# A change to a kernel

A Trainium2 kernel in raw Bass. Each change is traced through the code before it is run; then its result is given, and at the end why.

## The inputs

From the reference program:

~~~python
kernel_name = 'mk_conv_attn_hybrid_d4_conv_nchw384_r4_3f19fc'
~~~

The reference program's inputs, by name, type and shape:

~~~text
x: float32 [16, 96, 16, 16]
L0_conv_qkv_w: float32 [288, 96]
L0_conv_proj_w: float32 [96, 96]
L0_conv_proj_b: float32 [96]
L1_conv_Wq: float32 [96, 96]
L1_conv_Wk: float32 [96, 96]
L1_conv_Wv: float32 [96, 96]
L1_conv_head_w: float32 [6, 6]
L1_conv_gamma: float32 [6]
L1_conv_beta: float32 [6]
L1_conv_projW: float32 [96, 96]
L1_conv_projb: float32 [96]
L2_attn_w_attn: float32 [96, 288]
L2_attn_w_proj: float32 [96, 96]
L2_ffn_W1: float32 [384, 96]
L2_ffn_b1: float32 [384]
L2_ffn_W2: float32 [96, 384]
L2_ffn_b2: float32 [96]
L3_attn_qkv_w: float32 [288, 96]
L3_attn_qkv_b: float32 [288]
L3_attn_out_w: float32 [96, 96]
L3_attn_out_b: float32 [96]
L3_ffn_gate_w: float32 [96, 4]
L3_ffn_gate_b: float32 [4]
L3_ffn_w1: float32 [4, 96, 384]
L3_ffn_b1: float32 [4, 384]
L3_ffn_w2: float32 [4, 384, 96]
L3_ffn_b2: float32 [4, 96]
~~~

## The kernel

This version passes the check below. Parts that the changes do not touch are left out, as marked.

~~~python
import numpy as np
from contextlib import ExitStack
import concourse.bass as bass
from concourse import mybir
F32 = mybir.dt.float32
BF16 = mybir.dt.bfloat16
F32R = mybir.dt.float32r
ALU = mybir.AluOpType
ACT = mybir.ActivationFunctionType
AX = mybir.AxisListType
B, C, HH, WW = 16, 96, 16, 16
N = HH * WW
P = 128
NT = B * N // P
TPI = N // P
# ... lines 16 to 21 left out
NJ = HID // P
NG = 5
GI = B // NG
GT = GI * N
# ... lines 26 to 29 left out
START = 1
TR0 = 3
NEG = -1e30
ONE = C
# ... lines 34 to 61 left out
def hybrid_kernel(nc, x_d, w96_d, w128_d, out_d):
    ctx = ExitStack()
    with ctx:
        def sb(name, shape, dt=F32):
            return ctx.enter_context(nc.sbuf_tensor(name, shape, dt))
        sems = {}
        def sg(name):
            if name not in sems:
                sems[name] = ctx.enter_context(nc.semaphore(name))
            return sems[name]
        def own(l, what):
            return sg(f"l1_{what}" if l == 1 else f"causal_{what}")
        def upto(l, what, count):
            return own(l, what), count + (LOOP_ADDS[what] if l == 3 else 0)
        mix_d = nc.dram_tensor("l1_mix", [B, NH, N, HD], F32, kind="Internal").ap()
# ... lines 77 to 79 left out
        xc = sb("xc", [C, B * N])
        xn = sb("xn", [P, (B + 2) * N])
        tok_all = sb("tok", [P, TPI + NT, C])
        tok = tok_all[:, TPI:, :]
# ... lines 84 to 86 left out
        big = sb("big", [P, NJ * NG * GT])
# ... lines 88 to 92 left out
        chmv = sb("chmv", [P, NT, 2])
# ... lines 94 to 100 left out
        nmax = sb("nmax", [P, 2, 2, TPI])
        orec = sb("orec", [P, B + 1, TPI, NH])
        ob = sb("ob", [P, TPI, C])
# ... lines 104 to 111 stand in the diff
        ssq = sb("ssq", [P, 2, NH])
        var = sb("var", [P, 2, NH])
# ... lines 114 to 120 stand in the diff
            return w96[0:rows, a:b]
        def wb(name, rows=P):
            a, b = C128[name]
            return w128[0:rows, a:b]
        ident = wb("ident")
# ... lines 126 to 131 left out
        l0_xt = big[:, 0:NT * C].rearrange("p (t c) -> p t c", c=C)
        l0_bd = big[:, NT * C:NT * C + B * bd_w]
        l0_at = big[0:B * M, NT * C + B * bd_w:NT * C + B * bd_w + B * N]
# ... lines 135 to 141 left out
        s64 = sb("s64", [C, 6, B * M])
        stft = sb("stft", [B * M, C])
# ... lines 144 to 149 stand in the diff
        NS = NE * NJ
        NB = B * N // 512
        w2hl = nc.alloc_sbuf_tensor_at("w2hl", [P, 2, NS * C], F32R, offset=big_at)
        hhl = nc.alloc_sbuf_tensor_at("hhl", [P, 4, 2, 512], F32R, offset=big_at + 2304 * 4)
        gates = big[0:C, 6400:6400 + 4096].rearrange("p (b e t) -> p b e t", b=2, e=NE)
        ytmp = big[0:C, 10496:10496 + 1024].rearrange("p (b t) -> p b t", b=2)
# ... lines 156 to 170 left out
        def _(sp):
            half = B * N // 4
            for i in range(4):
                sp.dma_start(xc[:, i * half:(i + 1) * half], x_d[:, i * half:(i + 1) * half]).then_inc(sg(f"x_loaded{i}"), 16)
            sp.dma_start(w128[:, :], w128_d).then_inc(sg("w128_loaded"), 16)
            sp.dma_start(w96[:, :], w96_d).then_inc(sg("w96_loaded"), 16)
            flat = mix_d.rearrange("i g q d -> (i g q d)").rearrange("(t p c) -> p t c", p=P, c=C)
            def stack(l, n, par):
                sp.wait_ge(*upto(l, "hi", n + 1))
                for t, (hq, hk) in enumerate(((0, 0), (0, 1), (1, 0), (1, 1))):
                    if t == 1:
                        sp.wait_ge(*upto(l, "lo", n + 1))
                    parts = hl[:, par, :, :, :].rearrange("c a h x -> c (a h) x")[:, hq:hk + 3:hk + 2 - hq, :]
                    for hh in range(2):
                        r0 = hh * 4 * HD + t * HD
# ... lines 186 to 207 stand in the diff
                for par in range(2):
                    sp.wait_ge(*upto(l, f"stacked{par}", STK * (B // 2 + 1)))
            def load_gates(t):
                sp.dma_start(gates[:, t % 2], gate_d[:, t * 512:(t + 1) * 512].unsqueeze(0).broadcast_to([C, NE, 512])).then_inc(sg(f"moe_gates{t % 2}"), 16)
            sp.wait_ge(sg("moe_gate_t"), 1)
            sp.dma_start(gate_d.rearrange("e (t k) -> (e t) k", k=P), gate_t).then_inc(sg("moe_gate_stored"), 16)
            sp.wait_ge(sg("moe_gate_stored"), 16)
            load_gates(0)
            load_gates(1)
            for t in range(NB):
                sp.wait_ge(sg("moe_sum"), NE * (t + 1))
                sp.dma_start(out_d[:, t * 512:(t + 1) * 512], xc[:, t * 512:(t + 1) * 512]).then_inc(sg("stored"), 16)
                if t + 2 < NB:
                    load_gates(t + 2)
            sp.wait_ge(sg("stored"), 16 * NB)
        @block.gpsimd
        def _(pool):
            nc.gpsimd.memset(ones[:, :], 1.0).then_inc(sg("ones_set"), 1)
            nc.gpsimd.memset(l0_bd, 0.0).then_inc(sg("bd_zeroed"), 1)
            nc.gpsimd.memset(xn[:, B * N:], 1.0).then_inc(sg("pad_set"), 1)
            pool.wait_ge(sg("pad_set"), 1)
            pool.sem_inc(sg("zeroed"), START)
            for n, t in enumerate((qh[C:P], xn[C:P, 0:B * N], xb[C:P], kh[C:P], oc[C:P], vh[:, :, :, :, :], qk[:, :, :, :, :].bitcast(F32),
                      tok_all[:, 0:TPI, :], on_all[:, 0:TPI, :])):
                pool.wait_ge(sg("zeroed"), START + n)
# ... lines 233 to 239 stand in the diff
            pool.wait_ge(sg("w128_loaded"), 16)
            nc.gpsimd.tensor_copy(identb[:, :], ident).then_inc(sg("bf_consts"), 1)
            nc.gpsimd.tensor_copy(maskb[:, :], wb("mask")).then_inc(sg("bf_consts"), 1)
            pool.wait_ge(sg("pad_set"), 1)
            def stage(l, n, par):
                pool.wait_ge(sg("pad_set"), 1)
                nc.gpsimd.tensor_copy(xb[0:C, par, :], xn[0:C, bass.ds(n * N, N)]).then_inc(own(l, "xb"), 1)
            def mix(l, n, par):
                pool.wait_ge(sg("l1_q_sb"), n + 1)
                for g in range(NH):
                    last = nc.gpsimd.tensor_tensor(qh[0:C, par, g, :], qs[:, :], wa("l1_hw", C)[:, g:g + 1].broadcast_to([C, N]), ALU.mult)
# ... lines 251 to 256 left out
            def square_sums(m):
# ... lines 258 to 264 left out
                link(nc.gpsimd.tensor_scalar(esq[:, :, :], esq[:, :, :], float(N // 2), None, ALU.mult))
                link(nc.gpsimd.tensor_tensor(esq[:, :, :], esq[:, :, :], e[:, :, :, 2], ALU.add))
                link(nc.gpsimd.tensor_tensor(esq[:, :, 0], esq[:, :, 0], esq[:, :, 1], ALU.add))
                link(nc.gpsimd.tensor_tensor(esq[:, :, 0], esq[:, :, 0], rec, ALU.mult))
                link(nc.gpsimd.tensor_tensor(esq[:, :, 0], esq[:, :, 0], rec, ALU.mult))
                nc.gpsimd.tensor_tensor(ssq[:, m % 2, :], esq[:, 0:NH, 0], esq[:, NH:, 0], ALU.add).then_inc(sg("l1_ssq"), 1)
            def scale_outputs(m):
# ... lines 272 to 274 left out
                link(nc.gpsimd.tensor_tensor(rs, rs, wb("l1_gamma"), ALU.mult))
                link(nc.gpsimd.tensor_scalar(add, rs, -1.0 / N, None, ALU.mult))
                link(nc.gpsimd.tensor_tensor(add, add, wb("l1_beta"), ALU.add))
# ... lines 278 to 290 stand in the diff
                if l == 1:
                    pool.wait_ge(sg("l0_res"), 8)
                    nc.gpsimd.memset(et[:, 3:NH], 1.0).then_inc(sg("et_set"), 1)
                for n in range(2):
                    if l != 2:
                        pool.wait_ge(sg(f"l{l}_xn"), n + 1 if l == 1 else 1)
                        stage(l, n, n)
# ... lines 298 to 301 left out
                if l == 3:
                    nc.gpsimd.tensor_copy(w2hl[:, 0, :], wb("f3_w2")).then_inc(sg("f3_w2hi"), 1)
                    pool.wait_ge(sg("f3_w2hi"), 1)
                    nc.gpsimd.tensor_tensor(w2hl[:, 1, :], wb("f3_w2"), w2hl[:, 0, :].bitcast(F32), ALU.subtract).then_inc(sg("f3_w2lo"), 1)
                if l == 1:
                    pool.wait_ge(sg("l1_v_ps"), 1)
                    stage(l, 2, 0)
                    for i in range(B):
# ... lines 310 to 337 stand in the diff
                            pool.wait_ge(*upto(l, "v_ps", i + 1))
                            stage(l, i + 2, par)
                if l == 1:
                    nc.gpsimd.tensor_copy(w1hl[:, 0, :], wa("f3_w1")).then_inc(sg("f3_whi"), 1)
                    pool.wait_ge(sg("f3_whi"), 1)
                    nc.gpsimd.tensor_tensor(w1hl[:, 1, :], wa("f3_w1"), w1hl[:, 0, :].bitcast(F32), ALU.subtract).then_inc(sg("f3_wlo"), 1)
                if l == 3:
                    pool.wait_ge(*upto(l, "et0", START + 3 * B))
                    pool.wait_ge(*upto(l, "et1", START + 3 * B))
                    pool.wait_ge(*upto(l, "added", B + 1 + START))
# ... lines 348 to 365 left out
        def _(act):
            for name in ["l1_et0", "l1_et1", "causal_et1"]:
                act.sem_inc(sg(name), START)
# ... lines 369 to 371 left out
            def norm_tail(name):
                norm_sqrt(name, P, NT)
                act.wait_ge(sg("norm_scale"), TURN[name] // 8 + 1)
                for g in range(9):
                    if g < 8:
                        t = 4 * g + 3
                        nc.scalar.activation(on[:, t, :], tok[:, t, :], ACT.Identity, bias=st[:, 6, t:t + 1],
                                             scale=st[:, 5, t:t + 1]).then_inc(sg("ln_ta"), 1)
                    if g >= 1:
                        act.wait_ge(sg("ln_t_ps"), TURN[name] + g)
                        nc.scalar.activation(xn[0:C, (g - 1) * 512:g * 512], ps[0:C, 4 + (g - 1) % 4, :], ACT.Copy).then_inc(sg("xn_copied"), 1)
            norm_sqrt("gn0", C, B)
            for g in range(8):
                act.wait_ge(sg("l0_xt_ps"), g + 1)
                nc.scalar.activation(l0_xt[:, g * 4:(g + 1) * 4, :], ps[:, 4 + g % 2, 0:4 * C].rearrange("p (t c) -> p t c", c=C),
                                     ACT.Copy).then_inc(sg("l0_xt"), 1)
            act.wait_ge(sg("l0_dve"), L0_DVE["l0_logit"])
            nc.scalar.activation(aff[:, :, :], a0[:, :, :], ACT.Exp, scale=C ** -0.5).then_inc(sg("l0_act"), 1)
            nc.scalar.activation(st[:, 5, :], st[:, 4, :], ACT.Exp, scale=-C ** -0.5).then_inc(sg("l0_act"), 1)
            act.wait_ge(sg("l0_ps"), L0_PS["l0_qkv_ps"])
            nc.scalar.activation(qkv0[:, :, :], ps[0:C, 2, 0:3 * B * M].rearrange("p (a b) -> p a b", a=3), ACT.Copy).then_inc(sg("l0_act"), 1)
            act.wait_ge(sg("l0_dve"), L0_DVE["l0_sc"])
            nc.scalar.activation(pr2[:, :, :, :], pr[:, :, :, :], ACT.Exp, scale=(C // H0) ** -0.5).then_inc(sg("l0_act"), 1)
            act.wait_ge(sg("l0_ps"), L0_PS["l0_proj_ps"])
            nc.scalar.activation(s64[:, 5, :], ps[0:C, 0, 0:B * M], ACT.Identity, bias=wa("l0_pb", C)).then_inc(sg("l0_act"), 1)
            act.wait_ge(sg("l0_ps"), L0_PS["l0_stft_ps"])
            nc.scalar.activation(stft[:, :], ps[0:B * M, 1, 0:C], ACT.Copy).then_inc(sg("l0_act"), 1)
            for g in range(8):
                act.wait_ge(sg("l0_at_ps"), g + 1)
                nc.scalar.activation(l0_at[:, g * 512:(g + 1) * 512], ps[0:B * M, 4 + g % 2, :], ACT.Copy).then_inc(sg("l0_at"), 1)
            def copy_probs(l, k, h, hh):
                w = len(blocks(l)) * P
                act.wait_ge(*upto(l, "tr", TR0 + 2 * k + hh + 1))
                nc.scalar.activation(et[:, h, 0:w], ps[:, 4 + hh, 0:w], ACT.Copy).then_inc(own(l, f"et{hh}"), 1)
# ... lines 406 to 417 left out
            def queries(l, n, par, m=0):
                act.wait_ge(*upto(l, "q_ps", n + 1))
                if l == 1:
                    if not isinstance(n, int) or n > 0:
                        act.wait_ge(sg("l1_qmix"), n)
                    nc.scalar.activation(qs[:, :], ps[0:C, 7, 0:N], ACT.Copy, scale=QS).then_inc(sg("l1_q_sb"), 1)
                    nc.scalar.activation(kh[0:C, par, :], ps[0:C, 7, N:2 * N], ACT.Copy).then_inc(sg("l1_k_sb"), 1)
                else:
                    if not isinstance(n, int) or l == 3:
                        act.wait_ge(*upto(l, f"stacked{par}", m * STK))
                    nc.scalar.activation(hl[:, par, :, 0, :], ps[0:C, 7, :].rearrange("p (a t) -> p a t", a=2), ACT.Copy).then_inc(own(l, "hi"), 1)
            def outputs_to_sbuf(l, i):
                act.wait_ge(*upto(l, "av", i + 2))
                nc.scalar.activation(ots[0:C, :, :], ps[0:C, 6, :].rearrange("p (a t) -> p a t", a=2), ACT.Copy).then_inc(own(l, "ot"), 1)
# ... lines 432 to 458 stand in the diff
                    act.wait_ge(sg("l1_var"), m + 1)
                    rs = sca[:, m % 2, 0, :]
                    nc.scalar.activation(rs, var[:, m % 2, :], ACT.Ln).then_inc(sg("l1_logs"), 1)
                    logs[0] += 1
                    act.wait_ge(sg("l1_logs"), logs[0])
                    nc.scalar.activation(rs, rs, ACT.Exp, scale=-0.5).then_inc(sg("l1_rs"), 1)
            for l in (1, 2, 3):
# ... lines 466 to 473 left out
                if l != 2:
                    queries(l, 0, 0)
                    queries(l, 1, 1)
                if l != 2:
                    exps(l, 0, 0, 0)
                def unit(j, k, i):
                    u, par = j % 3, j // 3
                    if l > 1 and u == 2:
                        outputs_by_channel(l, i - 1)
                    if l > 1 or k + 1 < 3 * B:
# ... lines 484 to 497 stand in the diff
                        copy_probs(l, k, 2 * u, 0)
                    if l == 1 or u != 0:
                        copy_probs(l, k, 2 * u + 1, 1)
                    if l == 1 and u == 1:
                        inverse_root(i)
# ... lines 503 to 509 left out
                            unit(j, it * 6 + j, it * 2 + j // 3)
                outputs_to_sbuf(l, B - 1)
# ... lines 512 to 525 stand in the diff
                        n = HID // NG
                        nc.scalar.activation(wa("f2_w1", C)[:, g * n:(g + 1) * n], wa("f2_w1", C)[:, g * n:(g + 1) * n], ACT.Sign,
                                             bias=s64[:, 1, g:g + 1]).then_inc(sg("f2_w1s"), 1)
                    for g in range(NG):
                        n = C // NG
                        v = wb("f2_w2").rearrange("p (j o) -> p j o", j=NJ)[:, :, g * n:(g + 1) * n]
                        nc.scalar.activation(v, v, ACT.Sign, bias=amax[:, 3, g:g + 1]).then_inc(sg("f2_w2s"), 1)
                    norm_tail("lnf2")
                    act.sem_inc(sg("f2_y1"), 6)
                    for step in F2_ACT:
                        g = int(step[1])
                        if step[0] == "c":
                            for b in range(2):
                                for j in range(NJ):
                                    act.wait_ge(sg("f2_y1_ps"), g * 6 + (b * NJ + j + 1))
                                    nc.scalar.activation(y1[:, j, g * GT + b * (GT // 2):g * GT + (b + 1) * (GT // 2)], ps[:, b * NJ + j, 0:GT // 2],
                                                         ACT.Copy).then_inc(sg("f2_y1"), 1)
# ... lines 543 to 545 left out
            for g in range(8):
                act.wait_ge(sg("xres_ps"), g + 1)
                nc.scalar.activation(xc[:, g * 512:(g + 1) * 512], ps[0:C, g % 4, :], ACT.Copy).then_inc(sg("xres"), 1)
            norm_tail("lnf3")
            def split_high(t):
                if t >= 2:
                    act.wait_ge(sg("moe_h_ps"), NS * (t - 1))
                nc.scalar.activation(xhl[:, t % 2, 0, :], xn[:, t * 512:(t + 1) * 512], ACT.Copy).then_inc(sg("moe_xhi"), 1)
# ... lines 554 to 559 left out
            nc.scalar.activation(gate[:, 1, :, :], gate[:, 0, :, :], ACT.Exp).then_inc(sg("f3_gexp"), 1)
# ... lines 561 to 571 left out
        def _(pe):
            for name in ["l1_tr", "causal_tr"]:
                pe.sem_inc(sg(name), TR0)
            mm = nc.tensor.matmul
            def group_sums(name):
                pe.wait_ge(sg("gn_mv"), NORM[name])
                mm(ps[0:C, 0, 0:B], wb("avg3", C), chmv[0:C, 0:B, 0], start=True, stop=True).then_inc(sg("gn_mg"), 1)
                pe.wait_ge(sg("gn_e"), NORM[name])
                mm(ps[0:C, 0, B:2 * B], wb("avg3", C), st[0:C, 1, 0:B], start=True, stop=True).then_inc(sg("gn_vg"), 1)
# ... lines 581 to 601 left out
                    last = nc.tensor.transpose(ps[:, 4 + g % 2, t * C:(t + 1) * C], xn[0:C, a:a + P], wb("ident", C)[:, 0:C])
# ... lines 603 to 625 left out
            mm(ps[0:C, 0, 0:B * M], wa("l0_p", C), s64[:, 4, :], start=True, stop=True).then_inc(sg("l0_ps"), 1)
            pe.wait_ge(sg("l0_act"), L0_ACT["l0_stf2"])
            nc.tensor.transpose(ps[0:B * M, 1, 0:C], s64[:, 5, :], wb("ident", C)[:, 0:C]).then_inc(sg("l0_ps"), 1)
# ... lines 629 to 636 left out
            for g in range(8):
# ... lines 638 to 640 left out
                mm(ps[0:C, 2 + g % 2, :], stft[:, :], l0_at[:, g * 512:(g + 1) * 512], start=True, stop=True).then_inc(sg("l0_out_ps"), 1)
# ... lines 642 to 660 left out
            def project_qk(l, n, par):
                pe.wait_ge(*upto(l, "xb", n + 1))
                if not isinstance(n, int) or n >= 2:
                    pe.wait_ge(*upto(l, "v_sb", n - 1))
                    parts_ready(l, n - 1)
                mm(ps[0:C, 7, 0:N], wa(f"l{l}_q"), xb[:, par, :], start=True, stop=True)
                mm(ps[0:C, 7, N:2 * N], wa(f"l{l}_k"), xb[:, par, :], start=True, stop=True).then_inc(own(l, "q_ps"), 1)
            def parts_ready(l, n):
                for what in ("q_sb", "k_sb") if l == 1 else ("hi", "lo"):
                    if l == 1:
                        pe.wait_ge(sg(f"l1_{what}"), n + 1)
                    else:
                        pe.wait_ge(*upto(l, what, n + 1))
            def project_v(l, n, par):
                for t in range(TPI):
                    last = mm(ps[:, 7, t * C:(t + 1) * C], xb[:, par, t * P:(t + 1) * P], wa(f"l{l}_v"), start=True, stop=True)
                last.then_inc(own(l, "v_ps"), 1)
# ... lines 678 to 682 left out
                        last = nc.tensor.transpose(ps[:, 6, a:a + C], ots[0:C, g, q * P:(q + 1) * P], wb("ident", C)[:, 0:C])
# ... lines 684 to 694 left out
            def weigh_values(l, par, g):
                for tc in range(TPI):
                    q0 = 0 if l == 1 or tc == 0 else P
                    for r in range(3):
                        last = mm(ps[32 * r:32 * (r + 1), 6, g * N + q0:(g + 1) * N], vh[:, par, tc, 3 * g + r, :],
# ... lines 700 to 707 left out
            def output_sums(m, copied):
                if 0 <= m < B:
                    pe.wait_ge(sg("l1_ot"), copied)
                    pe.wait_ge(sg("l1_ssq"), m + 1)
# ... lines 712 to 754 stand in the diff
                    pe.wait_ge(sg("l0_res"), 8)
                if l == 3:
# ... lines 757 to 763 left out
                if l != 2:
                    mm(ps[0:C, 6, :], ident[:, 0:C], xn[:, B * N:(B + 2) * N], start=True, stop=True)
                    project_qk(l, 0, 0)
# ... lines 767 to 773 left out
                def unit(j, k, i):
# ... lines 775 to 780 left out
                    if u == 0:
                        for hh in range(2):
                            pe.wait_ge(*upto(l, f"et{hh}", START + k))
                        weigh_values(l, npar, 1).then_inc(own(l, "av"), 1)
                    if l > 1 and u == 0:
                        pe.wait_ge(sg("causal_added"), i + (LOOP_ADDS["added"] if l == 3 else 0) + START)
                        project_qk(l, i + 2, par)
                    for hh in range(2):
# ... lines 789 to 792 left out
                        pe.wait_ge(*upto(l, f"et{hh}", START + k))
                        for b, (qc, tc) in enumerate(blocks(l)):
                            last = nc.tensor.transpose(ps[:, 4 + hh, b * P:(b + 1) * P], ee[:, u, hh, qc, tc * P:(tc + 1) * P], ident)
# ... lines 796 to 806 stand in the diff
                        if l == 1:
                            output_sums(i - 2, i + 1)
# ... lines 809 to 828 stand in the diff
                        else:
                            pe.wait_ge(*upto(l, "oc", i + 1))
# ... lines 831 to 840 left out
                for hh in range(2):
                    pe.wait_ge(*upto(l, f"et{hh}", START + 3 * B))
                weigh_values(l, (B - 1) % 2, 1).then_inc(own(l, "av"), 1)
                if l == 1:
                    output_sums(B - 2, B + 1)
                outputs(l, B - 1)
# ... lines 847 to 870 stand in the diff
                    pe.wait_ge(*upto(l, "v_sb", B + 1))
                    project_outputs(l, B - 1)
                if l > 1:
# ... lines 874 to 876 left out
                    parts_ready(l, B + 1)
                    pe.wait_ge(*upto(l, "added", B + 1 + START))
                if l == 2:
                    pe.wait_ge(sg("f2_wsum"), 2)
                    mm(ps[0:C, 0, 0:NG], ones[0:C, 0:C], s64[:, 0, 0:NG], start=True, stop=True)
                    mm(ps[:, 1, 0:NG], ones[:, :], amax[:, 2, :], start=True, stop=True).then_inc(sg("f2_wtot"), 1)
# ... lines 883 to 948 left out
            nc.tensor.transpose(ps[:, 0, P:2 * P], gate[:, 0, :, :].rearrange("p t e -> p (t e)"), ident).then_inc(sg("moe_gate_ps"), 1)
# ... lines 950 to 956 left out
        def _(dve):
# ... lines 958 to 989 left out
            def token_stats(tiles):
                for t in tiles:
                    last = V.bn_stats(chst[:, t, :], tok[:, t, :])
                link(last)
                for t in tiles:
                    last = V.bn_aggr(chmv[:, t, :], chst[:, t, :])
                return last
# ... lines 997 to 1014 left out
            V.tensor_scalar(stf[:, :], stf[:, :], 1.0 / (SB * SB), None, ALU.mult).then_inc(sg("l0_dve"), 1)
# ... lines 1016 to 1019 left out
            V.tensor_tensor(a0[:, :, :], lg, last_dim(st[:, 4, :], M), ALU.subtract).then_inc(sg("l0_dve"), 1)
# ... lines 1021 to 1024 left out
            V.tensor_tensor(aff[:, :, :], aff[:, :, :], last_dim(st[:, 7, :], M), ALU.mult).then_inc(sg("l0_dve"), 1)
# ... lines 1026 to 1034 left out
            V.tensor_tensor(s64[:, 2, :], ps[0:C, 3, 0:B * M], s64[:, 1, :], ALU.mult).then_inc(sg("l0_dve"), 1)
            dve.wait_ge(sg("l0_act"), L0_ACT["l0_qkv"])
            q0, k0, v0 = (qkv0[:, a, :].rearrange("p (i m) -> p i m", m=M) for a in range(3))
            V.tensor_tensor(pr[:, :, :, :], last_dim(q0, M), mid_dim(k0, 2, M), ALU.mult).then_inc(sg("l0_dve"), 1)
# ... lines 1039 to 1043 left out
            V.tensor_tensor(pr_f, sc, last_dim(s64[:, 3, :], M), ALU.subtract).then_inc(sg("l0_dve"), 1)
# ... lines 1045 to 1050 left out
            for g in range(8):
                dve.wait_ge(sg("l0_out_ps"), g + 1)
                V.tensor_tensor(xc[:, g * 512:(g + 1) * 512], ps[0:C, 2 + g % 2, :], xc[:, g * 512:(g + 1) * 512], ALU.add).then_inc(sg("l0_res"), 1)
# ... lines 1054 to 1064 left out
            def keys(l, n, par, m=0):
                if l > 1:
                    dve.wait_ge(*upto(l, "hi", n + 1))
                    if not isinstance(n, int) or l == 3:
                        dve.wait_ge(*upto(l, f"stacked{par}", m * STK))
                    V.tensor_tensor(hl[:, par, :, 1, :], ps[0:C, 7, :].rearrange("p (a t) -> p a t", a=2), hl[:, par, :, 0, :].bitcast(F32), ALU.subtract).then_inc(own(l, "lo"), 1)
            def values(l, n, par):
                dve.wait_ge(*upto(l, "v_ps", n + 1))
                if not isinstance(n, int) or n > 0:
                    dve.wait_ge(*upto(l, "av", n))
                src = ps[:, 7, 0:TPI * C].rearrange("p (t h d) -> p t h d", t=TPI, d=HD)
                V.tensor_copy(vh[:, par, :, :, 0:HD], src).then_inc(own(l, "v_sb"), 1)
            def normalise_outputs(l, i):
# ... lines 1078 to 1083 left out
                for q in range(TPI):
# ... lines 1085 to 1088 left out
                    last = V.tensor_tensor(dst.rearrange("p (h d) -> p h d", d=HD), src[:, q, :, 0:HD], last_dim(rec[:, q, :], HD), ALU.mult)
                last.then_inc(own(l, "on" if l > 1 else "added"), 1)
            def add_outputs(l, i):
                dve.wait_ge(*upto(l, "out_ps", i + 2))
                tv = tok_all[:, bass.ds(i * TPI + TPI, TPI), :]
                V.tensor_tensor(tv, ps[:, 7, 0:TPI * C].rearrange("p (t c) -> p t c", c=C), tv, ALU.add).then_inc(own(l, "added"), 1)
            def variance(m):
                if 0 <= m < B:
                    dve.wait_ge(sg("l1_ssq_ps"), m + 1)
                    if m >= 2:
                        dve.wait_ge(sg("l1_out"), m - 1)
# ... lines 1100 to 1115 stand in the diff
                    dve.wait_ge(sg("l1_xn"), B)
                    link(V.tensor_tensor(st[0:C, 7, 0:B], chmv[0:C, 0:B, 0], st[0:C, 5, 0:B], ALU.mult))
                    link(V.tensor_tensor(st[0:C, 7, 0:B], st[0:C, 7, 0:B], st[0:C, 6, 0:B], ALU.add))
                    link(V.tensor_scalar(st[0:C, 7, 0:B], st[0:C, 7, 0:B], float(N), None, ALU.mult))
# ... lines 1120 to 1122 left out
                if l != 2:
                    w = 2 if l == 1 else 3
                    V.tensor_scalar(wa(f"l{w}_q"), wa(f"l{w}_q"), QS, None, ALU.mult).then_inc(sg(f"l{w}_wq"), 1)
                    keys(l, 0, 0)
                    values(l, 0, 0)
# ... lines 1128 to 1130 left out
                def unit(j, k, i):
# ... lines 1132 to 1141 left out
                    if l > 1 and u == 0:
                        copy_probs(0)
                        keys(l, i + 2, par, it + 1)
                        copy_probs(1)
                    if l > 1 and u == 1:
                        values(l, i + 1, npar)
# ... lines 1148 to 1150 left out
                    if l == 1:
                        dve.wait_ge(sg("l1_exp"), 2 * k + 2)
                        if u == 0 and i >= 2:
                            dve.wait_ge(sg("l1_ssq"), i - 1)
                        for hh in range(2):
# ... lines 1156 to 1174 stand in the diff
                            unit(i % 2 * 3 + u, 3 * i + u, i)
                else:
# ... lines 1177 to 1179 left out
                normalise_outputs(l, B - 1)
                if l > 1:
# ... lines 1182 to 1196 stand in the diff
                    w2v = wb("f2_w2").rearrange("p (j o) -> p j o", j=NJ)
                    for j in range(NJ):
# ... lines 1199 to 1202 left out
                    V.tensor_scalar(s64[:, 1, 0:NG], ps[0:C, 0, 0:NG], -1.0 / (n1 * C), None, ALU.mult)
                    V.tensor_scalar(amax[:, 3, :], ps[:, 1, 0:NG], -1.0 / (n2 * HID), None, ALU.mult).then_inc(sg("f2_z"), 1)
                    V.memset(wa("f2_w1", C)[:, NG * n1:HID], 0.0).then_inc(sg("f2_w1z"), 1)
# ... lines 1206 to 1213 left out
                    for step in F2_DVE:
# ... lines 1215 to 1224 left out
                        elif what == "y":
                            if g == 0:
                                dve.wait_ge(sg("f2_w2s"), NG)
                            for b in range(2):
                                dve.wait_ge(sg("f2_y2_ps"), 2 * g + b + 1)
                                t0 = g * 6 + b * 3
                                V.tensor_tensor(y2[:, t0:t0 + 3, :], ps[:, 6 + b, 0:3 * C].rearrange("p (t c) -> p t c", c=C),
                                                mid_dim(wb("f2_b2"), 1, 3), ALU.add).then_inc(sg("f2_y2"), 1)
# ... lines 1233 to 1242 left out
            for t in range(2):
                dve.wait_ge(sg("moe_xhi"), t + 1)
                V.tensor_tensor(xhl[:, t, 1, :], xn[:, t * 512:(t + 1) * 512], xhl[:, t, 0, :].bitcast(F32), ALU.subtract).then_inc(sg("moe_x"), 1)
# ... lines 1246 to 1249 left out
            V.tensor_tensor(gl, gp, last_dim(st[:, 0, :], NE), ALU.subtract).then_inc(sg("f3_gl"), 1)
# ... lines 1251 to 1276 left out
            V.tensor_tensor(by_expert, ge, last_dim(st[:, 1, :], NE), ALU.mult).then_inc(sg("f3_gate"), 1)
            def split_low(t):
                dve.wait_ge(sg("moe_xhi"), t + 1)
                V.tensor_tensor(xhl[:, t % 2, 1, :], xn[:, t * 512:(t + 1) * 512], xhl[:, t % 2, 0, :].bitcast(F32), ALU.subtract).then_inc(sg("moe_x"), 1)
# ... lines 1281 to 1355 left out
~~~

## The check

Each version is built for the chip and then run in the instruction-level simulator with its race detector on. The run must end, and the outputs must be finite and agree with the reference within bounds. A version can fail by a data race, a semaphore race, a deadlock, NaN or inf, wrong values, a read of memory that it has not written, or a refusal by the build. The simulator fills memory that was never written with NaN and refuses most reads of bytes that still belong to an earlier tile.

## Change 1, to the kernel above

~~~diff
--- before.py
+++ after.py
@@ -104,8 +104,7 @@
         oc = sb("oc", [P, N])
         ee = sb("ee", [P, 3, 2, TPI, N])
         ots = sb("ots", [P, 2, N])
-        mixin = sb("mixin", [P, 2, TPI, C])
-        mixt = sb("mixt", [P, N])
+        onn = sb("onn", [P, 2, 4, C])
         w1hl = sb("w1hl", [P, 2, NE * HID], F32R)
         est = sb("est", [P, 2, TPI, NH, 6])
         esq = sb("esq", [P, TPI * NH, 2])
@@ -114,7 +113,7 @@
         eps = sb("eps", [P, 1])
         vsum = sb("vsum", [P, 2, C])
         sca = sb("sca", [P, 2, 2, NH])
-        lnr = sb("lnr", [P, TPI])
+        lnr = sb("lnr", [P, 2, 4])
         ps = ctx.enter_context(nc.psum_tensor("ps", [P, 8, 512], F32))
         def wa(name, rows=P):
             a, b = C96[name]
@@ -144,6 +143,7 @@
         xsr = big[0:C, 2048:2048 + B * P].rearrange("p (i r) -> p i r", r=P)
         et = big[:, 4096:4096 + NH * 2 * N].rearrange("p (h x) -> p h x", h=NH)
         xt = big[:, 4096:4096 + NT * C].rearrange("p (t c) -> p t c", c=C)
+        mixt = big[:, 10240:10240 + 1024].rearrange("p (a t) -> p a t", a=2)
         qh = big[:, 7168:7168 + 2 * NH * N].rearrange("p (a h t) -> p a h t", a=2, h=NH)
         y1 = big[:, :].rearrange("p (j t) -> p j t", j=NJ)
         y2 = on
@@ -186,22 +186,18 @@
                         sp.dma_start(qk[r0:r0 + HD, par, :, :, :].bitcast(F32),
                                      parts[hh * (C // 2):(hh + 1) * (C // 2)].bitcast(F32)).then_inc(own(l, f"stacked{par}"), 16)
             for m in range(B):
-                if m >= B - 4 and m < B - 2:
-                    stack(2, m - (B - 4), m % 2)
                 sp.wait_ge(sg("l1_out"), m + 1)
                 for q in range(TPI):
                     sp.dma_start(mix_d[m, :, q * P:(q + 1) * P, :].rearrange("g q d -> q g d"),
                                  on1[:, q, m + 1, :].rearrange("p (g d) -> p g d", d=HD)).then_inc(sg("l1_stored"), 16)
                 sp.wait_ge(sg("l1_stored"), 16 * TPI * (m + 1))
-                if m >= 2:
-                    sp.wait_ge(sg("l1_mt_ps"), m - 1)
-                sp.dma_start(mixin[:, m % 2, :, :], flat[:, m * TPI:(m + 1) * TPI, :]).then_inc(sg(f"l1_mixed{m % 2}"), 16)
-            for par in range(2):
-                sp.wait_ge(sg(f"l1_mixed{par}"), 16 * (B // 2))
+                sp.dma_start(tok[:, m * TPI:(m + 1) * TPI, :], flat[:, m * TPI:(m + 1) * TPI, :]).then_inc(sg(f"l1_mixed{m % 2}"), 16)
             for l in (2, 3):
-                if l == 3:
-                    stack(l, 0, 0)
-                    stack(l, 1, 1)
+                stack(l, 0, 0)
+                stack(l, 1, 1)
+                if l == 2:
+                    for par in range(2):
+                        sp.wait_ge(sg(f"l1_mixed{par}"), 16 * (B // 2))
                 with sp.Fori(0, B // 2) as it:
                     for par in range(2):
                         stack(l, it * 2 + (par + 2), par)
@@ -233,7 +229,7 @@
                 nc.gpsimd.memset(t, 0.0).then_inc(sg("zeroed"), 1)
             pool.wait_ge(sg("zeroed"), START + 9)
             for n, t in enumerate((xn[ONE:ONE + 1, :], xb[ONE:ONE + 1, :, :], oc[ONE:ONE + 1, :], vh[:, :, :, :, HD:HD + 1],
-                                   mixt[C:P, :])):
+                                   mixt[C:P, :, :])):
                 nc.gpsimd.memset(t, 1.0).then_inc(sg("ones_rows"), 1)
                 pool.wait_ge(sg("ones_rows"), n + 1)
             nc.gpsimd.memset(eps[:, :], 1e-5).then_inc(sg("eps_set"), 1)
@@ -278,13 +274,13 @@
                 nc.gpsimd.tensor_tensor(o, o, mid_dim(last_dim(rs, HD), 1, TPI), ALU.mult)
                 link(nc.gpsimd.tensor_tensor(vo, vo, last_dim(add, HD), ALU.mult))
                 nc.gpsimd.tensor_tensor(o, o, mid_dim(vo, 1, TPI), ALU.add).then_inc(sg("l1_out"), 1)
-            def normed_tokens(m):
-                pool.wait_ge(sg("l1_scale"), m + 1)
-                if m >= 1:
-                    pool.wait_ge(sg("l1_t_ps"), m)
-                for t in range(TPI):
-                    last = nc.gpsimd.tensor_scalar(ob[:, t, :], tok[:, m * TPI + t, :], chmv[:, m * TPI + t, 0:1], lnr[:, t:t + 1],
-                                                   ALU.subtract, ALU.mult)
+            def normed_tokens(g):
+                pool.wait_ge(sg("l1_scale"), g + 1)
+                if g >= 2:
+                    pool.wait_ge(sg("l1_t_ps"), g - 1)
+                for t in range(2, 4):
+                    a = g * 4 + t
+                    last = nc.gpsimd.tensor_scalar(onn[:, g % 2, t, :], tok[:, a, :], chmv[:, a, 0:1], lnr[:, g % 2, t:t + 1], ALU.subtract, ALU.mult)
                 last.then_inc(sg("l1_normed"), 1)
             for l in (1, 2, 3):
                 pool.wait_ge(sg("w96_loaded"), 16)
@@ -310,28 +306,26 @@
                         pool.wait_ge(sg("l1_s_ps"), i * 3 + 3)
                         if i + 2 < B:
                             mix(l, i + 2, i % 2)
-                        if i >= 4:
-                            normed_tokens(i - 4)
                         if i < B - 1:
                             pool.wait_ge(sg("l1_v_ps"), i + 2)
                             if i + 3 < B:
                                 stage(l, i + 3, (i + 1) % 2)
-                            else:
-                                pool.wait_ge(sg("l2_xn"), i + 4 - B)
-                                stage(2, i + 3 - B, (i + 1) % 2)
                         if i >= 2:
                             scale_outputs(i - 2)
                         if i >= 1:
                             square_sums(i - 1)
                     square_sums(B - 1)
                     scale_outputs(B - 2)
-                    normed_tokens(B - 4)
                     scale_outputs(B - 1)
-                    for m in range(B - 3, B):
-                        normed_tokens(m)
+                    for g in range(8):
+                        normed_tokens(g)
+                        if g < 2:
+                            pool.wait_ge(sg("l2_xn"), 1)
+                            pool.wait_ge(sg("l1_v_ps"), B)
+                            stage(2, g, g)
                 else:
                     if l == 2:
-                        pool.wait_ge(sg("l2_xn"), B)
+                        pool.wait_ge(sg("l2_xn"), 8)
                     with pool.Fori(0, B // 2) as it:
                         for par in range(2):
                             i = it * 2 + par
@@ -432,27 +426,29 @@
             def outputs_by_channel(l, i):
                 act.wait_ge(*upto(l, "oc_ps", i + 2))
                 nc.scalar.activation(oc[0:C, :], ps[0:C, 6, 0:N], ACT.Copy).then_inc(own(l, "oc"), 1)
-            def mixed_tokens(i):
-                m = i - 4
-                if 0 <= m < B:
-                    act.wait_ge(sg("l1_y_ps"), m + 1)
-                    nc.scalar.activation(tok[:, m * TPI:(m + 1) * TPI, :], ps[:, 7, 0:TPI * C].rearrange("p (t c) -> p t c", c=C),
-                                         ACT.Copy).then_inc(sg("l1_tok"), 1)
-                m = i - 5
-                if 0 <= m < B:
-                    act.wait_ge(sg("l1_t_ps"), m + 1)
-                    nc.scalar.activation(xn[0:C, m * N:(m + 1) * N], ps[0:C, 7, TPI * C:TPI * C + N], ACT.Copy).then_inc(sg("l2_xn"), 1)
             logs = [0]
-            def inverse_deviation(i):
-                m = i - 4
-                if 0 <= m < B:
-                    act.wait_ge(sg("l1_stats"), m + 1)
-                    if m >= 1:
-                        act.wait_ge(sg("l1_normed"), m)
-                    nc.scalar.activation(lnr[:, :], chmv[:, m * TPI:(m + 1) * TPI, 1], ACT.Ln, bias=eps[:, :]).then_inc(sg("l1_logs"), 1)
-                    logs[0] += 1
-                    act.wait_ge(sg("l1_logs"), logs[0])
-                    nc.scalar.activation(lnr[:, :], lnr[:, :], ACT.Exp, scale=-0.5).then_inc(sg("l1_scale"), 1)
+            def mixed_copy(g):
+                act.wait_ge(sg("l1_mt_ps"), g + 1)
+                if g >= 2:
+                    act.wait_ge(sg("l1_y_ps"), g - 1)
+                nc.scalar.activation(mixt[0:C, g % 2, :], ps[0:C, 4 + g % 2, :], ACT.Copy).then_inc(sg("l1_mt"), 1)
+            def mixed_tokens(g):
+                act.wait_ge(sg("l1_y_ps"), g + 1)
+                nc.scalar.activation(tok[:, g * 4:(g + 1) * 4, :], ps[:, 2 + g % 2, 0:4 * C].rearrange("p (t c) -> p t c", c=C),
+                                     ACT.Copy).then_inc(sg("l1_tok"), 1)
+            def inverse_deviation(g):
+                act.wait_ge(sg("l1_stats"), g + 1)
+                if g >= 2:
+                    act.wait_ge(sg("l1_normed"), g - 1)
+                    act.wait_ge(sg("l1_normed_v"), g - 1)
+                r = lnr[:, g % 2, :]
+                nc.scalar.activation(r, chmv[:, g * 4:(g + 1) * 4, 1], ACT.Ln, bias=eps[:, :]).then_inc(sg("l1_logs"), 1)
+                logs[0] += 1
+                act.wait_ge(sg("l1_logs"), logs[0])
+                nc.scalar.activation(r, r, ACT.Exp, scale=-0.5).then_inc(sg("l1_scale"), 1)
+            def normed_channels(g):
+                act.wait_ge(sg("l1_t_ps"), g + 1)
+                nc.scalar.activation(xn[0:C, g * 512:(g + 1) * 512], ps[0:C, g % 2, :], ACT.Copy).then_inc(sg("l2_xn"), 1)
             def inverse_root(i):
                 m = i - 2
                 if 0 <= m < B:
@@ -484,14 +480,9 @@
                         exps(l, k + 1, (j + 1) % 2, (u + 1) % 3)
                     if u == 0:
                         outputs_to_sbuf(l, i - 1)
-                    if l == 1 and u == 0:
-                        mixed_tokens(i)
                     if l == 1 and u == 1:
                         if i + 2 < B:
                             queries(l, i + 2, par)
-                        else:
-                            queries(2, i + 2 - B, par)
-                        inverse_deviation(i)
                     if l > 1 and u == 0:
                         queries(l, i + 2, par, (k - j) // 6 + 1 if isinstance(k, int) else it + 1)
                     if l == 1 or u == 1:
@@ -512,14 +503,21 @@
                 if l > 1:
                     outputs_by_channel(l, B - 1)
                 if l == 1:
-                    mixed_tokens(B)
                     inverse_root(B)
-                    inverse_deviation(B)
+                    for g in range(11):
+                        if g < 8:
+                            mixed_copy(g)
+                        if 1 <= g < 9:
+                            mixed_tokens(g - 1)
+                        if g == 2:
+                            inverse_root(B + 1)
+                        if 2 <= g < 10:
+                            inverse_deviation(g - 2)
+                        if g >= 3:
+                            normed_channels(g - 3)
+                        if g in (5, 7):
+                            queries(2, (g - 5) // 2, (g - 5) // 2)
                     exps(2, 0, 0, 0)
-                    inverse_root(B + 1)
-                    for i in range(B + 1, B + 5):
-                        mixed_tokens(i)
-                        inverse_deviation(i)
                 if l == 2:
                     act.wait_ge(sg("f2_z"), 1)
                     for g in range(NG):
@@ -712,43 +710,32 @@
                     pe.wait_ge(sg("l1_xsum"), 1)
                     mm(ps[:, 6, 4 * C:5 * C], xsr[:, m, :], wa("l1_v", C), start=True, stop=True)
                     mm(ps[:, 6, 5 * C:5 * C + NH], ones[:, :], ssq[:, m % 2, :], start=True, stop=True).then_inc(sg("l1_ssq_ps"), 1)
-            def mixed_to_channels(m):
-                if 0 <= m < B:
-                    pe.wait_ge(sg(f"l1_mixed{m % 2}"), 16 * (m // 2 + 1))
-                    for t in range(TPI):
-                        last = nc.tensor.transpose(ps[0:C, 7, TPI * C + t * P:TPI * C + (t + 1) * P], mixin[:, m % 2, t, :], ident)
-                    last.then_inc(sg("l1_mt_ps"), 1)
-            def project_mixed(m):
-                if 0 <= m < B:
-                    pe.wait_ge(sg("l1_mt"), m + 1)
-                    pe.wait_ge(sg("l1_v_sb"), min(m + 5, B))
-                    for t in range(TPI):
-                        a = (m * TPI + t) * P
-                        mm(ps[:, 7, t * C:(t + 1) * C], mixt[0:ONE + 1, t * P:(t + 1) * P], wa("l1_p", ONE + 1), start=True, stop=False)
-                        last = mm(ps[:, 7, t * C:(t + 1) * C], xc[:, a:a + P], wb("ident", C)[:, 0:C], start=False, stop=True)
-                    last.then_inc(sg("l1_y_ps"), 1)
-            def normed_back(m):
-                if 0 <= m < B:
-                    pe.wait_ge(sg("l1_normed"), m + 1)
-                    pe.wait_ge(sg("l1_v_sb"), min(m + 6, B))
-                    if m + 1 < B:
-                        pe.wait_ge(sg("l1_mt"), m + 2)
-                    for t in range(TPI):
-                        last = nc.tensor.transpose(ps[0:C, 7, TPI * C + t * P:TPI * C + (t + 1) * P], ob[:, t, :], ident)
-                    last.then_inc(sg("l1_t_ps"), 1)
-            def first_qk(n):
-                pe.wait_ge(sg("l2_wq"), 1)
-                pe.wait_ge(sg("l1_v_sb"), B - 1 + n)
-                if n == 0:
-                    parts_ready(1, B - 1)
-                else:
-                    parts_ready(2, 0)
-                project_qk(2, n, n)
-            def bank_read(i):
-                if i >= 4:
-                    pe.wait_ge(sg("l1_tok"), i - 3)
-                if i >= 5:
-                    pe.wait_ge(sg("l2_xn"), i - 4)
+            def mixed_to_channels(g):
+                for par in range(2):
+                    pe.wait_ge(sg(f"l1_mixed{par}"), 16 * (g + 1))
+                if g >= 2:
+                    pe.wait_ge(sg("l1_mt"), g - 1)
+                for t in range(4):
+                    last = nc.tensor.transpose(ps[0:C, 4 + g % 2, t * P:(t + 1) * P], tok[:, g * 4 + t, :], ident)
+                last.then_inc(sg("l1_mt_ps"), 1)
+            def project_mixed(g):
+                pe.wait_ge(sg("l1_mt"), g + 1)
+                if g >= 2:
+                    pe.wait_ge(sg("l1_tok"), g - 1)
+                for t in range(4):
+                    a = (g * 4 + t) * P
+                    y = ps[:, 2 + g % 2, t * C:(t + 1) * C]
+                    mm(y, mixt[0:ONE + 1, g % 2, t * P:(t + 1) * P], wa("l1_p", ONE + 1), start=True, stop=False)
+                    last = mm(y, xc[:, a:a + P], wb("ident", C)[:, 0:C], start=False, stop=True)
+                last.then_inc(sg("l1_y_ps"), 1)
+            def normed_back(g):
+                pe.wait_ge(sg("l1_normed"), g + 1)
+                pe.wait_ge(sg("l1_normed_v"), g + 1)
+                if g >= 2:
+                    pe.wait_ge(sg("l2_xn"), g - 1)
+                for t in range(4):
+                    last = nc.tensor.transpose(ps[0:C, g % 2, t * P:(t + 1) * P], onn[:, g % 2, t, :], ident)
+                last.then_inc(sg("l1_t_ps"), 1)
             for l in (1, 2, 3):
                 if l == 1:
                     group_sums("gn1")
@@ -796,11 +783,8 @@
                         last.then_inc(own(l, "tr"), 1)
                     if u == 0:
                         if l == 1:
-                            bank_read(i)
                             if i + 2 < B:
                                 project_qk(l, i + 2, par)
-                            else:
-                                first_qk(i + 2 - B)
                         else:
                             outputs(l, i - 1)
                     if u == 1:
@@ -809,20 +793,12 @@
                             outputs(l, i - 1)
                         if l > 1 or i + 2 < B:
                             parts_ready(l, i + 2)
-                        else:
-                            parts_ready(2, i + 2 - B)
-                        if l == 1:
-                            mixed_to_channels(i - 3)
                         if l > 1 or i + 1 < B:
                             project_v(l, i + 1, npar)
-                        else:
-                            project_v(2, 0, 0)
                         if l > 1:
                             outputs_back(l, i - 1)
                     if u == 2:
                         if l == 1:
-                            normed_back(i - 4)
-                            project_mixed(i - 3)
                             pe.wait_ge(*upto(l, "added", i + 1))
                             if i >= 2:
                                 pe.wait_ge(sg("l1_var"), i - 1)
@@ -847,24 +823,34 @@
                 if l == 1:
                     pe.wait_ge(sg("l1_exp"), 6 * B)
                     pe.wait_ge(sg("l1_max"), 3 * B)
+                    for g in range(11):
+                        if g < 8:
+                            mixed_to_channels(g)
+                        if g == 2:
+                            pe.wait_ge(sg("l1_added"), B + 1)
+                            pe.wait_ge(sg("l1_var"), B - 1)
+                            output_sums(B - 1, B + 1)
+                        if 1 <= g < 9:
+                            project_mixed(g - 1)
+                        if g >= 3:
+                            normed_back(g - 3)
+                        if g == 5:
+                            pe.wait_ge(sg("l2_wq"), 1)
+                            parts_ready(1, B - 1)
+                            pe.wait_ge(sg("l1_v_sb"), B)
+                            project_qk(2, 0, 0)
+                        if g == 6:
+                            parts_ready(2, 0)
+                            project_v(2, 0, 0)
+                        if g == 7:
+                            pe.wait_ge(sg("causal_v_sb"), 1)
+                            project_qk(2, 1, 1)
+                    pe.wait_ge(sg("l1_var"), B)
+                    mm(ps[0:C, 6, :], ident[:, 0:C], xn[:, B * N:(B + 2) * N], start=True, stop=True)
+                    pe.wait_ge(sg("l2_xn"), 8)
                     keys_ready(2, 0, 0, 0)
                     score_unit(2, 0, 0, 0, 0)
                     score_unit(2, 0, 1, 1, 1)
-                    pe.wait_ge(sg("causal_v_sb"), 1)
-                    bank_read(B)
-                    mixed_to_channels(B - 3)
-                    normed_back(B - 4)
-                    project_mixed(B - 3)
-                    pe.wait_ge(sg("l1_added"), B + 1)
-                    pe.wait_ge(sg("l1_var"), B - 1)
-                    output_sums(B - 1, B + 1)
-                    for i in range(B + 1, B + 4):
-                        bank_read(i)
-                        mixed_to_channels(i - 3)
-                        normed_back(i - 4)
-                        project_mixed(i - 3)
-                    pe.wait_ge(sg("l1_var"), B)
-                    mm(ps[0:C, 6, :], ident[:, 0:C], xn[:, B * N:(B + 2) * N], start=True, stop=True)
                     pe.wait_ge(sg("l2_xn"), B)
                 if l > 1:
                     outputs_back(l, B - 1)
@@ -1100,16 +1086,17 @@
                     V.tensor_copy(vsum[:, m % 2, :], ps[:, 6, 4 * C:5 * C])
                     V.tensor_scalar(var[:, m % 2, :], ps[:, 6, 5 * C:5 * C + NH], 1.0 / (N * N), 1e-5 - 1.0 / (N * N),
                                     ALU.mult, ALU.add).then_inc(sg("l1_var"), 1)
-            def mixed_copy(m):
-                if 0 <= m < B:
-                    dve.wait_ge(sg("l1_mt_ps"), m + 1)
-                    if m >= 1:
-                        dve.wait_ge(sg("l1_y_ps"), m)
-                    V.tensor_copy(mixt[0:C, :], ps[0:C, 7, TPI * C:TPI * C + N]).then_inc(sg("l1_mt"), 1)
-            def mixed_stats(m):
-                if 0 <= m < B:
-                    dve.wait_ge(sg("l1_tok"), m + 1)
-                    token_stats(range(m * TPI, (m + 1) * TPI)).then_inc(sg("l1_stats"), 1)
+            def mixed_stats(g):
+                dve.wait_ge(sg("l1_tok"), g + 1)
+                token_stats(range(g * 4, g * 4 + 4)).then_inc(sg("l1_stats"), 1)
+            def normed_tokens(g):
+                dve.wait_ge(sg("l1_scale"), g + 1)
+                if g >= 2:
+                    dve.wait_ge(sg("l1_t_ps"), g - 1)
+                for t in range(2):
+                    a = g * 4 + t
+                    last = V.tensor_scalar(onn[:, g % 2, t, :], tok[:, a, :], chmv[:, a, 0:1], lnr[:, g % 2, t:t + 1], ALU.subtract, ALU.mult)
+                last.then_inc(sg("l1_normed_v"), 1)
             for l in (1, 2, 3):
                 if l == 1:
                     group_norm("gn1")
@@ -1156,19 +1143,11 @@
                             for q in range(TPI):
                                 last = V.bn_stats(est[:, par, q, 2 * u + hh, :], ee[:, u, hh, q, :])
                         last.then_inc(sg("l1_est"), 1)
-                        if u == 0:
-                            mixed_stats(i - 4)
                     if l == 1 and u == 1:
                         normalise_outputs(l, i - 1)
                         variance(i - 2)
-                        if i + 2 >= B:
-                            keys(2, i + 2 - B, par)
                         if i + 1 < B:
                             values(l, i + 1, npar)
-                        else:
-                            dve.wait_ge(sg("l1_av"), B)
-                            values(2, 0, 0)
-                        mixed_copy(i - 3)
                 if l == 1:
                     for i in range(B):
                         for u in range(3):
@@ -1182,15 +1161,19 @@
                     add_outputs(l, B - 1)
                 if l == 1:
                     variance(B - 2)
-                    mixed_copy(B - 3)
-                    mixed_stats(B - 4)
+                    for g in range(10):
+                        if 1 <= g < 9:
+                            mixed_stats(g - 1)
+                        if g == 2:
+                            variance(B - 1)
+                        if g >= 2:
+                            normed_tokens(g - 2)
+                        if g in (5, 7):
+                            keys(2, (g - 5) // 2, (g - 5) // 2)
+                        if g == 6:
+                            values(2, 0, 0)
                     maxima(2, 0, 0)
                     maxima(2, 1, 1)
-                    variance(B - 1)
-                    for i in range(B + 1, B + 4):
-                        mixed_copy(i - 3)
-                        mixed_stats(i - 4)
-                dve.wait_ge(*upto(l, "added", B + 1 + (0 if l == 1 else START)))
                 if l == 2:
                     n1, n2 = HID // NG, C // NG
                     V.tensor_reduce(out=s64[:, 0, 0:NG], in_=wa("f2_w1", C)[:, 0:NG * n1].rearrange("p (g o) -> p g o", g=NG), axis=AX.X, op=ALU.add).then_inc(sg("f2_wsum"), 1)
~~~

### Trace

1. The hunks, in order.
 - Buffers: `mixin` and SBUF `mixt` go; `onn` [P,2,4,C] arrives; `lnr` becomes [P,2,4].
 - `mixt` becomes a view of `big` at 10240, 1024 wide.
 - SP: `stack(2,…)` leaves the m loop; mixed DMAs now land in `tok`; the `l1_mt_ps` wait goes.
 - Pool: ones rows of the new `mixt`; `normed_tokens` by groups of four tiles, tiles 2 and 3; `stage(2,…)` moved; the `l2_xn` wait becomes 8.
 - ACT: `mixed_copy`, `mixed_tokens`, `inverse_deviation`, `normed_channels` by group, in a tail of 11 trips.
 - PE: grouped helpers on banks 4/5, 2/3 and 0/1; the tail is rewritten around kept lines.
 - DVE: `mixed_stats` and `normed_tokens` by group; tail rewritten; the wait on `added` goes.

2. Space in `big`. `xn` shapes and `GT = GI * N` give GI = 16 // 5 = 3 and GT = 768. `l1_nch`-style sizes are unseen, but the removed `f2` gating uses 6 banks as `b * NJ + j`, so NJ = 3. `big` is then 3 * 5 * 768 = 11520 columns, and `mixt` ends at 11264. `qh` starts at 7168; `weigh_values` uses heads `3 * g + r` for two g, so NH = 6, and `qh` takes 2 * 6 * 256 = 3072 columns, ending exactly at 10240. `et` takes 4096 to 7168. No overlap with these live views.

3. Row 96 of `mixt`. Does the bias row exist before `project_mixed` reads `mixt[0:ONE + 1, …]`? Pool does `memset(t, 1.0)` on `mixt[C:P, :, :]`, partitions 96 to 127, and ACT writes rows 0 to 95 only. The read covers rows 0 to 96, all written. Where `l0_at` ends depends on `bd_w`, whose line is left out, but it occupies rows 0 to B*M only.

4. Banks in the PE tail. Are scores still being read from 0 to 3? `pe.wait_ge(sg("l1_exp"), 6 * B)` and `l1_max` at 3 * B stand ahead of the group loop. Banks 4 and 5 were emptied by `copy_probs`; the PE has waited for `et{hh}` at START + 3 * B. Each group's own reuse is guarded: `mixed_to_channels(g)` waits `l1_mt` g-1, `project_mixed(g)` waits `l1_tok` g-1, `normed_back(g)` waits `l2_xn` g-1. At g = 2 the counts are 1, 1 and 1, each naming group 0's evacuation.

5. Tail trip by trip. Trip 0: PE transposes group 0, ACT copies it. Trip 1: PE group 1, then `project_mixed(0)` on `l1_mt` 1; ACT `mixed_copy(1)`, `mixed_tokens(0)`. Trip 2: ACT `inverse_root(B + 1)`, needing `l1_var` at B; DVE reaches `variance(B - 1)` after stats of group 1, which need `l1_tok` 2; ACT has issued `mixed_tokens(1)` before `inverse_root`. PE has issued `output_sums(B - 1, …)` before `project_mixed(1)`; its `l1_var` B-1 comes from `variance(B - 2)`, ahead of the DVE loop. No cycle there.

6. Pool against the tail. `scale_outputs(B - 1)` stands before `normed_tokens(0)`. Does the mixed group 0 depend on Pool's later work? SP needs `l1_out` up to 2 for group 0 and up to 16 for group 7. The last needs `l1_rs` from `inverse_root(B + 1)`, at ACT trip 2, which needs only groups up to 2 of `mixed_copy`. Those need `l1_out` up to 6. The chain goes forward.

7. Stage for layer 2. `normed_tokens(0)` on Pool then waits `l2_xn` 1, from `normed_channels(0)` at ACT trip 3. That needs `l1_t_ps` 1 from `normed_back(0)` at PE trip 3, fed by `l1_normed` and `l1_normed_v` 1. Tokens 0 to 511 are ready, enough for stages of images 0 and 1 (256 columns each). PE trip 5 runs `project_qk(2, 0, 0)` after these. This closes.

8. Shared DMA semaphore. SP issues m = 0 and m = 2 on `l1_mixed0`. Formerly `l1_mt_ps` at m-1 stood between, so the earlier had landed. Now only `l1_out` and `l1_stored` waits stand there, neither of which covers the mixed DMA. The Trainium skill states in its DMA page that completion is not FIFO per issuing engine and that two DMAs in flight on one semaphore can fill each other's count. PE's `wait_ge(l1_mixed0, 16 * (g + 1))` at g = 0 could therefore be met by increments of m = 0 and m = 2 mixed. This is a real hole in ordering: a semaphore race that is possible, with several microseconds of `l1_stored` round trips between the two issues making it unlikely in the actual timing.

9. Count of `l2_xn`. Who increments it? The removed `mixed_tokens(i)` gave one per image, B = 16 in all. The new `normed_channels(g)` runs for `if g >= 3: normed_channels(g - 3)` with g in `range(11)`, so g - 3 is 0 to 7: eight increments. `norm_tail` increments `xn_copied`, not this. Pool's wait was changed to 8 and PE gained `pe.wait_ge(sg("l2_xn"), 8)`.

10. Is any old wait left? In the PE hunk, after the two kept `score_unit` lines and the removed block, the context line `pe.wait_ge(sg("l2_xn"), B)` stands unchanged. The hunk header agrees: 9 context lines with 15 removed make 24, with 25 added make 34, so that line is in the new file. It sits under `if l == 1:` and asks for 16 from a semaphore that ends at 8. The old total of 16 came from `mixed_tokens` alone and matched this wait, so no further increments are indicated.

11. Consequence. PE stops there after its first two layer-2 score units. Layer 2's values, transposes and outputs never issue; ACT, DVE, Pool and SP then wait on PE's semaphores. No schedule avoids it.

12. Remaining places. `onn` is read by PE after both `l1_normed` and `l1_normed_v`, tiles 0 and 1 from DVE, 2 and 3 from Pool: all four written. `lnr` reuse waits for both consumers. The dropped DVE wait on `added` falls in left-out context.

13. Weighing. The hang at `pe.wait_ge(sg("l2_xn"), B)` is certain; the `l1_mixed` sharing comes earlier in time and is the main rival, but it depends on DMA completions crossing or on the detector objecting. The forecast is a hang.

Verdict before the run: it deadlocks (chance of passing: 2 in 100).

### Result

The version deadlocked.

~~~text
DeadlockException: Deadlock detected!
simulate(): machine quiescent with 8 timeline(s) still parked — deadlock:
  The program has branches, so an instruction said to be still to come may never run.
  Core 0: PE is stuck at I-4858 (EventSemaphore, just after kernel.py:657): l2_xn (Sem143) is 8 and must be >= 16. Everything found on this core that adds to it has run; ACT I-2015 (Activation, kernel.py:451) is the last in program order.
  Core 0: ACT is stuck at I-2047 (Activation, kernel.py:425): causal_av (Sem191) is 0 and must be >= 1. PE I-4889 (Matmult, kernel.py:697) would add 1, but comes 18 instructions after I-4858, where PE is stuck; 5 more instructions would add to it.
  Core 0: DVE is stuck at I-7703 (TensorReduce, kernel.py:1048): causal_s_ps (Sem227) is 2 and must be >= 3. PE I-4879 (Matmult, kernel.py:657) would add 1, but comes 10 instructions after I-4858, where PE is stuck; 13 more instructions would add to it.
  Core 0: SP is stuck at I-172 (DMACopy, kernel.py:186): causal_hi (Sem110) is 2 and must be >= 3. ACT I-2056 (Activation, kernel.py:422) would add 1, but comes 3 instructions after I-2047, where ACT is stuck; 5 more instructions would add to it.
  Core 0: PL is stuck at I-997 (EventSemaphore, just before kernel.py:242): causal_v_ps (Sem148) is 1 and must be >= 2. PE I-4963 (Matmult, kernel.py:674) would add 1, but comes 60 instructions after I-4858, where PE is stuck; 4 more instructions would add to it.
~~~

## Trying a fix

Step 10 found this fault. The message's PE I-4858 is its kept line `pe.wait_ge(sg("l2_xn"), B)`: the semaphore is 8, the wait asks 16, and ACT I-2015 was the last to add. The wait at 8 before `keys_ready(2, 0, 0, 0)` already covers all of `xn`, so deletion suffices.

~~~diff
--- before.py
+++ after.py
@@ -852,5 +852,4 @@
                     score_unit(2, 0, 0, 0, 0)
                     score_unit(2, 0, 1, 1, 1)
-                    pe.wait_ge(sg("l2_xn"), B)
                 if l > 1:
                     outputs_back(l, B - 1)
~~~

Eight groups give eight increments, and every printed wait on `l2_xn` then asks for at most 8, so PE goes on into the loop of layer 2. The risk is what the hang hid: nothing after this point has run, and a report on `l1_mixed0` or `l1_mixed1`, whose DMAs now have no wait between them, could still come. PE had passed those waits without one, which makes a pass likelier than not. Chance of passing: 77 in 100.

The patched version failed with a data race.

~~~text
RaceCondition: Single-core race (core 0)
READ(tok) without proper synchronization with prior op WRITE(tok) which is DVE instruction #1329, but this READ is only synchronized with DVE instructions through #1328.
Prior Instruction I-8405 : DVE TensorTensor wait:S[causal_out_ps]>=34 out=[dt.float32@tok_set+3072:[[3264, 128], [1, 192]]] in=[dt.float32@ps_set+3584:[[4096, 128], [1, 192]], dt.float32@tok_set+3072:[[3264, 128], [1, 192]]] op=AluOpType.add  update:S[causal_added]++1
Current Instruction I-8436 : DVE BNStats out=[dt.float32@chst_set+180:[[192, 128], [1, 6]]] in=[dt.float32@tok_set+3072:[[3264, 128], [1, 96]]] 
~~~

### A second try, on top of the first

The first fault is gone; the race is a second one that the hang hid. I-8405, a wait for 34 on `causal_out_ps`, is the add of `add_outputs(l, B - 1)` in layer 3, and I-8436 is a `bn_stats` of `token_stats` over the same bytes of `tok`. DVE is synchronised through its #1328, while the add is #1329. Change 1 removed the wait on `added` that stood between them. In layer 2 DVE reads `f2_wtot` results from PSUM, and PE waited for `added` first; layer 3 likely has no such detour before its statistics. A repair has to make DVE wait for its own last add, since queue order alone does not complete it. Restoring the line ahead of `if l == 2:` does so, with the same count PE already waits for.

~~~diff
--- before.py
+++ after.py
@@ -1174,4 +1174,5 @@
                     maxima(2, 0, 0)
                     maxima(2, 1, 1)
+                dve.wait_ge(*upto(l, "added", B + 1 + (0 if l == 1 else START)))
                 if l == 2:
                     n1, n2 = HID // NG, C // NG
~~~

The awaited total includes the increment of I-8405, so the later reads of `tok` follow its write. DVE itself has issued all B + 1 additions before this line in every layer, and the same counts stood there before change 1, so no deadlock should come of it. What remains is code after the first statistics of layer 3, which has not run in this version; the change touches little of it. Chance of passing: 88 in 100.

The patched version passed the check.

The last run confirms that both faults are gone in the simulator; the patched version was not run on a chip. The patch cures. It keeps the groups and gives up only the removal of the `added` wait. The run after the first try went without that wait and drew no report before layer 3, so only layer 3 is shown to need it. In layer 1 it orders nothing new, since `variance(B - 1)` follows PE's wait `pe.wait_ge(sg("l1_added"), B + 1)`. One statement in the tries needs correction. "no wait between them" is false: `l1_out` and `l1_stored` waits stand between the `l1_mixed` DMAs. That DVE reads "`f2_wtot` results" after waiting rests on left-out lines, as does the count of additions "in every layer".

## Why change 1 failed

The first rule comes from the code and the message: a wait above the total of all increments never ends. Before the change the 16 per-image increments met it. A chip would hang too (not run); the Trainium skill's page on debugging hangs lists unsatisfiable semaphore waits as a cause.

The second rule comes from the race report: a DVE read of bytes that an earlier DVE instruction wrote needs a wait that covers the write, or an explicit drain between the two. The Trainium skill's page on VectorE says that the pipeline flush does not make a same-engine read after a write safe. It also reports that one intervening DVE instruction removed the stale read in its measurement. The numbers I-8405 and I-8436 leave room for other instructions between the two, so it is not shown that a chip would have read stale data here. Before the change the wait on `added` stood between the last `add_outputs` and the statistics. The hang hid this loss, because layer 3 was never reached.

The trace in hindsight. The forecast before the first run was right. Steps 9 and 10 decided it: eight increments against a kept wait for 16, with the hunk count of 24 and 34 lines correct.

Step 11 is false in part: "Layer 2's values, transposes and outputs never issue". `project_v(2, 0, 0)` at g == 6 did run, and the message shows `causal_v_ps` at 1. It is also loose in saying that SP waits on a semaphore of PE: SP is parked on `causal_hi`, which ACT adds to. Step 2 calls the lines with `b * NJ + j` removed; the diff keeps them, and NJ = 3 still follows.

Step 8's two DMAs still share `l1_mixed0` in the patched version, and the check accepted it, so the "real hole" is not borne out. Its clause that neither wait "covers the mixed DMA" does not hold. A DMA's semaphore increment lands only after every earlier write from the same DMA engine. The stores of m = 1 and the mixed DMA of m = 0 go through SP's queue, and each has 128 partitions as its slowest dimension, so each uses all 16 engines. The full `l1_stored` count for m = 1 therefore implies that the increments of m = 0 have landed, and SP issues m = 2 after that wait. An increment ordered after those that a wait counted is safe. This is inferred from the code; no chip run was made.

Step 12 is false where it puts the dropped `added` wait in left-out context: the diff prints the removed line. It is the line whose loss the second run reported as a race on `tok` in layer 3, so the trace missed a second fault there.

To carry over. When a change alters how often a semaphore is incremented, as here from once per image to once per group, recount the total and compare it with every wait on that name, including unchanged context lines after the rewritten block. When it also drops a wait, look for the later read that the wait protected, in each layer that shares the line and on the same engine too.
